# Step-0 maximum subtraction on the Vector engine at the end of projection: its operand and the semaphore it waits on

A Trainium2 kernel in raw Bass, reviewed for correctness before it was run.

## The reference

~~~python
import numpy as np
import jax
import jax.numpy as jnp
def _softmax(x, axis=-1):
    return jax.nn.softmax(x, axis=axis)
def _gelu(x):
    return jax.nn.gelu(x, approximate=True)
def _silu(x):
    return jax.nn.silu(x)
def _sigmoid(x):
    return jax.nn.sigmoid(x)
def _layernorm(x, axis=-1, eps=1e-5):
    m = jnp.mean(x, axis=axis, keepdims=True)
    v = jnp.var(x, axis=axis, keepdims=True)
    return (x - m) / jnp.sqrt(v + eps)
def _scatter_add(tgt, idx, src, axis=0):
    return tgt.at[idx].add(src)
def _segment_sum(src, seg, n):
    return jax.ops.segment_sum(src, seg, n)
kernel_name = 'mk_conv_seq_d1_conv_nchw256_136b67'
def setup_inputs(seed: int = 0):
    np.random.seed(seed)
    _w = jnp.asarray
    def _rec_inputs():
        import jax
        import jax.numpy as jnp
        _gk = jax.random.key(seed)
        x = -0.0002928 + 1 * jax.random.normal(jax.random.fold_in(_gk, 1), (4, 256, 64, 64), jnp.float32)
        return x
    x = _rec_inputs()
    def _L0_conv_setup():
        import jax, jax.numpy as jnp
        import numpy as np
        B, C, H, W = (4, 256, 64, 64)
        CK = C // 8
        key = jax.random.key(seed)
        ks = jax.random.split(key, 9)
        s = 0.02
        return {'x': jax.random.normal(ks[0], (B, C, H, W), dtype=jnp.float32), 'Wq': jax.random.normal(ks[1], (CK, C), dtype=jnp.float32) * s, 'bq': jnp.zeros((CK,), dtype=jnp.float32), 'Wk': jax.random.normal(ks[2], (CK, C), dtype=jnp.float32) * s, 'bk': jnp.zeros((CK,), dtype=jnp.float32), 'Wv': jax.random.normal(ks[3], (C, C), dtype=jnp.float32) * s, 'bv': jnp.zeros((C,), dtype=jnp.float32), 'gamma': jnp.asarray(0.01, dtype=jnp.float32), 'Wf': jax.random.normal(ks[4], (C, 2 * C), dtype=jnp.float32) * s, 'bf': jnp.zeros((C,), dtype=jnp.float32)}
    _L0_conv_all = _L0_conv_setup()
    _L0_conv_in = {k: v for k, v in _L0_conv_all.items() if k in ('Wq', 'bq', 'Wk', 'bk', 'Wv', 'bv', 'gamma', 'Wf', 'bf', )}
    del _L0_conv_all
    return {
        "x": x,
        "L0_conv_Wq": _L0_conv_in["Wq"],
        "L0_conv_bq": _L0_conv_in["bq"],
        "L0_conv_Wk": _L0_conv_in["Wk"],
        "L0_conv_bk": _L0_conv_in["bk"],
        "L0_conv_Wv": _L0_conv_in["Wv"],
        "L0_conv_bv": _L0_conv_in["bv"],
        "L0_conv_gamma": _L0_conv_in["gamma"],
        "L0_conv_Wf": _L0_conv_in["Wf"],
        "L0_conv_bf": _L0_conv_in["bf"],
    }
def reference(x, L0_conv_Wq, L0_conv_bq, L0_conv_Wk, L0_conv_bk, L0_conv_Wv, L0_conv_bv, L0_conv_gamma, L0_conv_Wf, L0_conv_bf):
    import jax
    import jax.numpy as jnp
    def _L0_conv_ref(x, Wq, bq, Wk, bk, Wv, bv, gamma, Wf, bf):
        import jax, jax.numpy as jnp
        import numpy as np
        B, C, H, W = (4, 256, 64, 64)
        CK = C // 8
        b, c, h, w = x.shape
        n = h * w
        xf = x.reshape(b, c, n)
        q = jnp.einsum('oc,bcn->bon', Wq, xf) + bq[None, :, None]
        k = jnp.einsum('oc,bcn->bon', Wk, xf) + bk[None, :, None]
        v = jnp.einsum('oc,bcn->bon', Wv, xf) + bv[None, :, None]
        d_k = q.shape[1]
        att = jnp.einsum('bdi,bdj->bij', q, k) / jnp.sqrt(jnp.asarray(d_k, x.dtype))
        att = jax.nn.softmax(att, axis=-1)
        out = jnp.einsum('bcj,bij->bci', v, att).reshape(b, c, h, w)
        out = gamma * out
        cat = jnp.concatenate([out, x], axis=1)
        fused = jnp.einsum('oc,bchw->bohw', Wf, cat) + bf[None, :, None, None]
        return fused
    def _gn(v, G=32, eps=1e-5):
        B_, C_, H_, W_ = v.shape
        g = v.reshape(B_, G, C_ // G, H_, W_)
        m = jnp.mean(g, axis=(2, 3, 4), keepdims=True)
        s = jnp.var(g, axis=(2, 3, 4), keepdims=True)
        return ((g - m) / jnp.sqrt(s + eps)).reshape(v.shape)
    def _ln_c(v, eps=1e-6):
        m = jnp.mean(v, axis=1, keepdims=True)
        s = jnp.var(v, axis=1, keepdims=True)
        return (v - m) / jnp.sqrt(s + eps)
    def _ln_t(v, eps=1e-5):
        m = jnp.mean(v, axis=-1, keepdims=True)
        s = jnp.var(v, axis=-1, keepdims=True)
        return (v - m) / jnp.sqrt(s + eps)
    def _to_tokens(v):
        B_, C_, H_, W_ = v.shape
        return v.reshape(B_, C_, H_ * W_).transpose(0, 2, 1)
    def _from_tokens(t, like):
        B_, C_, H_, W_ = like.shape
        return t.transpose(0, 2, 1).reshape(B_, C_, H_, W_)
    x = _L0_conv_ref(x, L0_conv_Wq, L0_conv_bq, L0_conv_Wk, L0_conv_bk, L0_conv_Wv, L0_conv_bv, L0_conv_gamma, L0_conv_Wf, L0_conv_bf)
    return x
_drawn_inputs = setup_inputs
def setup_inputs(seed=0):
    import zlib
    import numpy as np
    out = dict(_drawn_inputs(seed))
    spreads = {'L0_conv_bq': (0.0, 2.0),
     'L0_conv_bk': (0.0, 2.0),
     'L0_conv_bv': (0.0, 2.0),
     'L0_conv_bf': (0.0, 0.1)}
    factors = {'L0_conv_Wq': 25.934, 'L0_conv_Wk': 25.584, 'L0_conv_Wv': 25.517}
    for name, (base, spread) in spreads.items():
        noise = np.random.default_rng([zlib.crc32(name.encode()), seed]).standard_normal(out[name].shape)
        drawn = base * np.exp(spread * noise) if base else spread * noise
        out[name] = jnp.asarray(drawn.astype(out[name].dtype))
    for name, factor in factors.items():
        out[name] = (out[name] * factor).astype(out[name].dtype)
    return out
~~~

## The kernel before

This version failed with a data race:

~~~text
PsumBankConflict: PSUM bank conflict (core 0): Activation READ(ps_t) and the earlier DVE READ(ps_t) both use PSUM bank 5, partitions 0-31, and nothing orders them: the earlier instruction is DVE instruction #71 and engine Activation is only synchronized with DVE instructions through #68. Two engines may not access one 2048-byte PSUM bank within the same 32-partition quadrant at the same time, reads included and whether or not their bytes overlap (here partitions 0-127 on DVE and 0-127 on Activation): the bank is one single-ported RAM per partition and the hardware does not arbitrate. On trn2 the NEFF runs to completion and NRT reports TRAINIUM_NC_ERROR_TYPE_PSUM_COLLISION (NRT_EXEC_COMPLETED_WITH_ERR, code 1004), a colliding read can return corrupted data and a colliding Activation or DVE write is mostly dropped; measured for every pairing of a PE write, an Activation read or write and a DVE read or write in one block, clean across quadrants and across banks. Order the two with a semaphore wait, or put them on different banks. (neuron-cc's scheduler fences such pairs, in a pass concourse does not run; Tile serializes the accesses to each PSUM bank.)
Prior Instruction I-8145 : DVE TensorTensor wait:S[m_ready]>=1 out=[dt.float32@raw_set:[[12288, 128], [1, 1024]]] in=[dt.float32@raw_set:[[12288, 128], [1, 1024]], dt.float32@ps_t_set+256:[[512, 128], [0, 4], [1, 256]]] op=AluOpType.subtract  update:S[sub0_done]++1
[cut]
~~~

~~~python
import concourse.bass as bass
from concourse import mybir
from contextlib import ExitStack
F32 = mybir.dt.float32
F32R = mybir.dt.float32r
ALU = mybir.AluOpType
ACT = mybir.ActivationFunctionType
AX_X = mybir.AxisListType.X
P = 128
W = 512
def attention_conv(nc, x, wkqT, wv, wf1T, wf2T, vectors, out):
    IMAGES, C_IN, N = x.shape
    CK = wkqT.shape[1] // 2
    VECTORS = vectors.shape[1]
    KT = C_IN // P
    CHUNKS = N // W
    JT = N // P
    JC = W // P
    I = 256
    BLOCKS = N // I
    IT = I // P
    JQ = 4
    QUADS = JT // JQ
    STEPS = BLOCKS * QUADS
    SLOTS = 12
    AHEAD = 12
    HALVES = 2 * STEPS
    BANKS = 3
    CV = C_IN + 2
    OUTS = 3
    R3 = 3 * CK
    SCALE = float(CK) ** -0.5
    assert C_IN == KT * P == 2 * P and R3 == 96 and CHUNKS == 8 and BLOCKS == 16 and QUADS == 8 and OUTS == 3
    BETWEEN = {4: 8, 5: 9, 6: 10, 7: 11}
    MADE = {q: k for k, q in enumerate((0, 1, 2, 3, 8, 4, 9, 5, 10, 6, 7, 11))}
    USES = [len(range(r, BLOCKS, OUTS)) for r in range(OUTS)]
    x_v = x.rearrange("b (k p) n -> b p k n", p=P)
    out_v = out.rearrange("b (k p) n -> b p k n", p=P)
    conv_d = nc.dram_tensor("conv_d", (IMAGES, C_IN, N), F32, kind="Internal").ap()
    conv_v = conv_d.rearrange("b (k p) n -> b p k n", p=P)
    with ExitStack() as ctx:
        def sb(name, shape, dt):
            return ctx.enter_context(nc.sbuf_tensor(name, shape, dt))
        def sem(name):
            return ctx.enter_context(nc.semaphore(name))
        keys = sb("keys", [R3, N], F32R)
        queries = sb("queries", [R3, N], F32R)
        val_hi = sb("val_hi", [P, JT, CV], F32R)
        val_lo = sb("val_lo", [P, JT, C_IN], F32R)
        raw = sb("raw", [P, SLOTS, JQ, I], F32)
        hi = sb("hi", [P, 2, JQ * I], F32R)
        lo = sb("lo", [P, 2, JQ * I], F32R)
        xf = sb("xf", [P, 2, KT, W], F32)
        conv_st = sb("conv_st", [P, KT, W], F32)
        result = sb("result", [P, OUTS, KT, I], F32)
        o_norm = sb("o_norm", [P, IT, C_IN], F32)
        top = sb("top", [P, 2, JQ, I], F32)
        top_m = sb("top_m", [P, OUTS, I], F32)
        top_j = sb("top_j", [P, I], F32)
        top_col = sb("top_col", [P, IT], F32)
        top_wide = sb("top_wide", [P, IT, P], F32)
        inv = sb("inv", [P, IT], F32)
        ident = sb("ident", [P, P], F32)
        wvf_hi = sb("wvf_hi", [P, KT, C_IN], F32R)
        wvf_lo = sb("wvf_lo", [P, KT, C_IN], F32R)
        wf2_hi = sb("wf2_hi", [P, KT, C_IN], F32R)
        wf2_lo = sb("wf2_lo", [P, KT, C_IN], F32R)
        wkq_hi = sb("wkq_hi", [P, KT, 4, CK], F32R)
        wkq_lo = sb("wkq_lo", [P, KT, 4, CK], F32R)
        kq = sb("kq", [P, W], F32R)
        place_k = sb("place_k", [P, R3], F32R)
        place_q = sb("place_q", [P, R3], F32R)
        vec = sb("vec", [P, VECTORS], F32)
        bias = sb("bias", [P, KT], F32)
        bv_c, bf_c, gam = vec[:, 0:KT], vec[:, KT:2 * KT], vec[:, 2 * KT:2 * KT + 1]
        bkq = vec[:, 2 * KT + 1:2 * KT + 2]
        wv_raw = raw[:, 8, 0:2]
        wf1_raw = raw[:, 8, 2:4]
        wf2_raw = raw[:, 9, 0:2]
        wkq_raw = raw[:, 9, 2, 0:KT * 2 * CK].rearrange("p (k n) -> p k n", k=KT)
        ps_s = ctx.enter_context(nc.psum_tensor("ps_s", [P, BANKS, 2, I], F32))
        ps_p = ctx.enter_context(nc.psum_tensor("ps_p", [P, 2, W], F32))
        ps_t = ctx.enter_context(nc.psum_tensor("ps_t", [P, W], F32))
        ps_o = ctx.enter_context(nc.psum_tensor("ps_o", [P, 2, W], F32))
        wkq_loaded, wvf_loaded, wf2_loaded = sem("wkq_loaded"), sem("wvf_loaded"), sem("wf2_loaded")
        vec_loaded = sem("vec_loaded")
        wkq_hi_done, wf2_hi_done, wvf_hi_done = sem("wkq_hi_done"), sem("wf2_hi_done"), sem("wvf_hi_done")
        wkq_split, wf2_split, wvf_split = sem("wkq_split"), sem("wf2_split"), sem("wvf_split")
        wvf_ready, id_zeroed, id_made, ones_done = sem("wvf_ready"), sem("id_zeroed"), sem("id_made"), sem("ones_done")
        x_loaded = [sem(f"x_loaded{i}") for i in range(2)]
        x_hi_done, x_split = sem("x_hi_done"), sem("x_split")
        kq_ready, kq_hi_done, kq_split = sem("kq_ready"), sem("kq_hi_done"), sem("kq_split")
        k_placed, q_placed, k_out, q_out = sem("k_placed"), sem("q_placed"), sem("k_out"), sem("q_out")
        conv_ready, conv_done = sem("conv_ready"), sem("conv_done")
        conv_stored = [sem(f"conv_stored{i}") for i in range(2)]
        v_ready, v_hi_done, v_free = sem("v_ready"), sem("v_hi_done"), sem("v_free")
        s_ready, raw_done, max_done = sem("s_ready"), sem("raw_done"), sem("max_done")
        top_j_done, top_t_ready, top_col_done = sem("top_j_done"), sem("top_t_ready"), sem("top_col_done")
        top_wide_done, m_ready = sem("top_wide_done"), sem("m_ready")
        m_done, sub0_done = sem("m_done"), sem("sub0_done")
        sub_done, hi_done, p_done, lo_done, pv_done = (
            sem("sub_done"), sem("hi_done"), sem("p_done"), sem("lo_done"), sem("pv_done"))
        o_half_ready = sem("o_half_ready")
        inv_done, o_scaled, o_turned, finished = sem("inv_done"), sem("o_scaled"), sem("o_turned"), sem("finished")
        conv_loaded = [sem(f"conv_loaded{i}") for i in range(OUTS)]
        stored = [sem(f"stored{i}") for i in range(OUTS)]
        def span(c):
            return slice(c * W, (c + 1) * W)
        def snap(eng, value):
            return value if isinstance(value, int) else eng.snap(value)
        def images(eng, project, attend, finish_last):
            def project_image(b, first):
                for c in range(CHUNKS):
                    project(b, c, first)
            def attend_image(b, last_image):
                attend(b, 0, 0, last_image)
                with eng.Fori(0, 4) as t:
                    for k in range(1, 4):
                        attend(b, t * 3 + k, k % 3, last_image)
                for n in range(13, BLOCKS):
                    attend(b, n, n % 3, last_image)
            project_image(0, True)
            with eng.Fori(0, IMAGES - 1) as b:
                attend_image(b, False)
                project_image(b + 1, False)
            attend_image(IMAGES - 1, True)
            finish_last(IMAGES)
        block = ctx.enter_context(nc.Block())
        @block.sync
        def _(sp):
            def load_x(b, c):
                sp.dma_start(xf[:, c % 2], x_v[bass.ds(b, 1), :, :, span(c)].rearrange(
                    "b p k n -> p (b k) n")).then_inc(x_loaded[c % 2], 16)
            def store_conv(b, c):
                for ot in range(KT):
                    sp.wait_ge(conv_done, b * (2 * CHUNKS) + (2 * c + ot + 1))
                    sp.dma_start(conv_v[bass.ds(b, 1), :, ot, span(c)].rearrange("b p n -> p (b n)"),
                                 conv_st[:, ot]).then_inc(conv_stored[ot], 16)
            def load_conv(b, n):
                sp.dma_start(result[:, n % OUTS], conv_v[bass.ds(b, 1), :, :, n * I:(n + 1) * I].rearrange(
                    "b p k n -> p (b k) n")).then_inc(conv_loaded[n % OUTS], 16)
            def store(b, n):
                sp.wait_ge(finished, b * BLOCKS + (n + 1))
                sp.dma_start(out_v[bass.ds(b, 1), :, :, n * I:(n + 1) * I].rearrange("b p k n -> p (b k) n"),
                             result[:, n % OUTS]).then_inc(stored[n % OUTS], 16)
            def project_image(b):
                for c in range(CHUNKS):
                    if c + 2 < CHUNKS:
                        sp.wait_ge(x_split, b * CHUNKS + (c + 1))
                        load_x(b, c + 2)
                    store_conv(b, c)
            def attend_image(b, last_image):
                if not last_image:
                    for c in range(2):
                        sp.wait_ge(x_split, b * CHUNKS + (CHUNKS - 1 + c))
                        load_x(b + 1, c)
                for i in range(2):
                    sp.wait_ge(conv_stored[i], b * (16 * CHUNKS) + 16 * CHUNKS)
                for n in range(OUTS):
                    load_conv(b, n)
                all_stored = [snap(sp, b * (16 * uses) + 16 * uses) for uses in USES]
                for n in range(BLOCKS):
                    store(b, n)
                    if n + OUTS < BLOCKS:
                        sp.wait_ge(stored[n % OUTS], b * (16 * USES[n % OUTS]) + 16 * (n // OUTS + 1))
                        load_conv(b, n + OUTS)
                for i in range(OUTS):
                    sp.wait_ge(stored[i], all_stored[i])
            load_x(0, 0)
            sp.dma_start(vec[:], vectors).then_inc(vec_loaded, 16)
            sp.dma_start(wf2_raw, wf2T.rearrange("(k p) n -> p k n", p=P)).then_inc(wf2_loaded, 16)
            sp.dma_start(wv_raw, wv.rearrange("(k p) n -> p k n", p=P)).then_inc(wvf_loaded, 16)
            sp.dma_start(wf1_raw, wf1T.rearrange("(k p) n -> p k n", p=P)).then_inc(wvf_loaded, 16)
            load_x(0, 1)
            project_image(0)
            with sp.Fori(0, IMAGES - 1) as b:
                attend_image(b, False)
                project_image(b + 1)
            attend_image(IMAGES - 1, True)
        @block.tensor
        def _(pe):
            def fold_weights():
                pe.wait_ge(wvf_loaded, 32)
                pe.wait_ge(vec_loaded, 16)
                for ct in range(KT):
                    for k in range(KT):
                        nc.tensor.matmul(ps_o[:, ct, 0:C_IN], wv_raw[:, k, ct * P:(ct + 1) * P], wf1_raw[:, k, :],
                                         start=(k == 0), stop=(k == KT - 1))
                for ot in range(KT):
                    for k in range(KT):
                        last = nc.tensor.matmul(ps_s[:, 0, ot, 0:1], wf1_raw[:, k, ot * P:(ot + 1) * P], bv_c[:, k:k + 1],
                                                start=(k == 0), stop=(k == KT - 1))
                last.then_inc(wvf_ready, 1)
            def product3(dst, a_hi, a_lo, b_hi, b_lo, halfway=None):
                terms = [(a, b, k) for k in range(KT) for a, b in ((a_hi, b_hi), (a_hi, b_lo), (a_lo, b_hi))]
                for i, (a, b, k) in enumerate(terms):
                    if i == len(terms) // 2 and halfway:
                        halfway()
                    last = nc.tensor.matmul(dst, a(k), b(k), start=(i == 0), stop=(i == len(terms) - 1))
                return last
            def x_hi(c):
                return hi[:, c % 2].rearrange("p (k n) -> p k n", k=KT)
            def x_lo(c):
                return lo[:, c % 2].rearrange("p (k n) -> p k n", k=KT)
            def scores(base, made, bank, jq, n):
                for half in range(2):
                    h = 2 * made + half
                    if not isinstance(h, int) or h >= BANKS:
                        pe.wait_ge(max_done, base + (h - 2))
                    for jl in range(2):
                        j = jq * JQ + 2 * half + jl
                        last = nc.tensor.matmul(ps_s[:, (bank + half) % BANKS, jl], keys[:, j * P:(j + 1) * P],
                                                queries[:, bass.ds(n * I, I)], start=True, stop=True)
                    last.then_inc(s_ready, 1)
            def turn_top(B, done):
                if done is not None:
                    pe.wait_ge(finished, done)
                pe.wait_ge(top_j_done, B + 1)
                for i in range(IT):
                    last = nc.tensor.transpose(ps_t[:, i * P:(i + 1) * P], top_j[:, i * P:(i + 1) * P], ident[:])
                last.then_inc(top_t_ready, 1)
            def spread_top(B):
                pe.wait_ge(top_wide_done, B + 1)
                for i in range(IT):
                    last = nc.tensor.transpose(ps_t[:, I + i * P:I + (i + 1) * P], top_wide[:, i], ident[:])
                last.then_inc(m_ready, 1)
            def turn_out(B):
                pe.wait_ge(o_scaled, B * IT)
                for i in range(IT):
                    for k in range(KT):
                        last = nc.tensor.transpose(ps_t[:, k * I + i * P:k * I + (i + 1) * P],
                                                   o_norm[:, i, k * P:(k + 1) * P], ident[:])
                last.then_inc(o_turned, 1)
            def project(b, c, first):
                C = snap(pe, b * CHUNKS + c)
                start = first and c == 0
                finishing = not first and c == 0
                last_chunk = c == CHUNKS - 1
                def project_kq(c, C):
                    pe.wait_ge(x_split, C + 1)
                    product3(ps_p[:, 0], lambda k: wkq_hi[:, k], lambda k: wkq_lo[:, k],
                             lambda k: x_hi(c)[:, k, :], lambda k: x_lo(c)[:, k, :]).then_inc(kq_ready, 1)
                def place_kq():
                    pe.wait_ge(kq_split, C + 1)
                    nc.tensor.matmul(ps_p[0:R3, 0], place_k[:], kq[:], start=True, stop=True).then_inc(k_placed, 1)
                    if not start:
                        pe.wait_ge(conv_done, C * 2)
                    nc.tensor.matmul(ps_p[0:R3, 1], place_q[:], kq[:], start=True, stop=True).then_inc(q_placed, 1)
                def convolve(dst, ot, halfway=None):
                    product3(dst, lambda k: wf2_hi[:, k, ot * P:(ot + 1) * P],
                             lambda k: wf2_lo[:, k, ot * P:(ot + 1) * P],
                             lambda k: x_hi(c)[:, k, :], lambda k: x_lo(c)[:, k, :], halfway).then_inc(conv_ready, 1)
                def project_values(j):
                    if j % 2 == 0:
                        pe.wait_ge(v_free, C * 2 + (j // 2 + 1))
                    last = product3(ps_o[:, j // 2, (j % 2) * C_IN:(j % 2 + 1) * C_IN],
                                    lambda k: x_hi(c)[:, k, j * P:(j + 1) * P], lambda k: x_lo(c)[:, k, j * P:(j + 1) * P],
                                    lambda k: wvf_hi[:, k], lambda k: wvf_lo[:, k])
                    if j % 2:
                        last.then_inc(v_ready, 1)
                def early_scores(q):
                    scores(b * HALVES, MADE[q], 2 * MADE[q] % BANKS, q % QUADS, q // QUADS)
                if last_chunk:
                    place_kq()
                    project_values(0)
                    pe.wait_ge(k_out, C + 1)
                    early_scores(c)
                    project_values(1)
                    convolve(ps_p[:, 0], 0)
                    project_values(2)
                    project_values(3)
                    turn_top(b * BLOCKS, None)
                    early_scores(BETWEEN[c])
                    pe.wait_ge(q_out, C + 1)
                    convolve(ps_p[:, 1], 1, lambda: spread_top(b * BLOCKS))
                    return
                if start:
                    pe.wait_ge(wkq_split, 1)
                elif finishing:
                    pe.wait_ge(lo_done, b * STEPS)
                else:
                    pe.wait_ge(k_out, C)
                project_kq(c, C)
                if start:
                    fold_weights()
                    pe.wait_ge(wvf_split, 1)
                    pe.wait_ge(ones_done, 1)
                if finishing:
                    turn_out(b * BLOCKS)
                project_values(0)
                project_values(1)
                if start:
                    pe.wait_ge(wf2_split, 1)
                elif finishing:
                    pe.wait_ge(finished, b * BLOCKS)
                else:
                    pe.wait_ge(conv_done, C * 2)
                convolve(ps_t[:], 0, place_kq)
                project_values(2)
                project_values(3)
                pe.wait_ge(k_out, C + 1)
                if c == CHUNKS - 2:
                    project_kq(c + 1, C + 1)
                if c in BETWEEN:
                    early_scores(BETWEEN[c])
                pe.wait_ge(q_out, C + 1)
                convolve(ps_p[:, 1], 1)
                early_scores(c)
            def attend(b, n, r, last_image):
                B = snap(pe, b * BLOCKS + n)
                Q = snap(pe, B * QUADS)
                H = snap(pe, Q * 2)
                first, last_block = isinstance(n, int) and n == 0, isinstance(n, int) and n == BLOCKS - 1
                def scores_ahead(t):
                    if isinstance(n, int) and n * QUADS + t + AHEAD >= STEPS:
                        return
                    a = t + AHEAD
                    for half in range(2):
                        pe.wait_ge(max_done, H + (2 * a + half - 2))
                        for jl in range(2):
                            j = a % QUADS * JQ + 2 * half + jl
                            last = nc.tensor.matmul(ps_s[:, (2 * (QUADS * r + a) + half) % BANKS, jl],
                                                    keys[:, j * P:(j + 1) * P],
                                                    queries[:, bass.ds((n + a // QUADS) * I, I)], start=True, stop=True)
                        last.then_inc(s_ready, 1)
                def values(t, i, v, p, width, opens, closes):
                    for jl in range(JQ):
                        j = t * JQ + jl
                        last = nc.tensor.matmul(ps_o[:, i, 0:width], p[:, t % 2, jl * I + i * P:jl * I + (i + 1) * P],
                                                v[:, j, 0:width], start=opens and jl == 0, stop=closes and jl == JQ - 1,
                                                skip_group_check=True)
                    return last
                def lead(t, i):
                    if t == 0:
                        if first:
                            pe.wait_ge(v_free, b * (2 * CHUNKS) + (2 * CHUNKS + 1 + i))
                        else:
                            pe.wait_ge(o_scaled, B * IT + (i + 1 - IT))
                    values(t, i, val_hi, hi, CV, t == 0, False)
                    values(t, i, val_lo, hi, C_IN, False, False)
                def trail(t, i):
                    last = values(t, i, val_hi, lo, CV, False, t == QUADS - 1)
                    if i == IT - 1:
                        last.then_inc(pv_done, 1)
                    elif t == QUADS - 1:
                        last.then_inc(o_half_ready, 1)
                for t in range(QUADS):
                    pe.wait_ge(hi_done, Q + (t + 1))
                    lead(t, 0)
                    if t == 0:
                        scores_ahead(t)
                        pe.wait_ge(lo_done, Q + (t + 1))
                        trail(t, 0)
                        lead(t, 1)
                        trail(t, 1)
                    elif t == QUADS - 1:
                        pe.wait_ge(lo_done, Q + (t + 1))
                        trail(t, 0)
                        scores_ahead(t)
                        lead(t, 1)
                        trail(t, 1)
                    else:
                        lead(t, 1)
                        if t == 1 and not first:
                            pe.wait_ge(m_done, B + 1)
                            turn_out(B)
                        if t == 5 and not last_block:
                            spread_top(B + 1)
                        scores_ahead(t)
                        pe.wait_ge(lo_done, Q + (t + 1))
                        trail(t, 0)
                        trail(t, 1)
                        if t == 4 and not last_block:
                            turn_top(B + 1, None if first else B)
            def finish_last(b):
                turn_out(b * BLOCKS)
            images(pe, project, attend, finish_last)
        @block.scalar
        def _(act):
            act.dma_start(wkq_raw, wkqT.rearrange("(k p) n -> p k n", p=P)).then_inc(wkq_loaded, 16)
            act.wait_ge(id_made, 1)
            nc.scalar.activation(inv[:, 0:1], ident[:, 0:1], ACT.Exp)
            act.wait_ge(wkq_loaded, 16)
            nc.scalar.activation(wkq_hi[:].rearrange("p k (r u) c -> p k r (u c)", r=2),
                                 wkq_raw.unsqueeze(2).broadcast_to((P, KT, 2, 2 * CK)), ACT.Copy).then_inc(wkq_hi_done, 1)
            def split_x(b, c):
                act.wait_ge(x_loaded[c % 2], b * (8 * CHUNKS) + 16 * (c // 2 + 1))
                nc.scalar.activation(hi[:, c % 2], xf[:, c % 2].rearrange("p k n -> p (k n)"),
                                     ACT.Copy).then_inc(x_hi_done, 1)
            def keep_scores(base, made, bank, slot):
                for half in range(2):
                    act.wait_ge(s_ready, base + (2 * made + half + 1))
                    nc.scalar.activation(raw[:, slot, 2 * half:2 * half + 2], ps_s[:, (bank + half) % BANKS],
                                         ACT.Copy).then_inc(raw_done, 1)
            def keep_top(B, r):
                act.wait_ge(m_ready, B + 1)
                nc.scalar.activation(top_m[:, r], ps_t[:, I:2 * I], ACT.Copy).then_inc(m_done, 1)
            def project(b, c, first):
                C = snap(act, b * CHUNKS + c)
                start = first and c == 0
                finishing = not first and c == 0
                last_chunk = c == CHUNKS - 1
                def kq_hi(C):
                    act.wait_ge(kq_ready, C + 1)
                    nc.scalar.activation(kq[:], ps_p[:, 0], ACT.Identity, bias=bkq).then_inc(kq_hi_done, 1)
                def keys_out():
                    act.wait_ge(k_placed, C + 1)
                    nc.scalar.activation(keys[:, span(c)], ps_p[0:R3, 0], ACT.Copy).then_inc(k_out, 1)
                def queries_out():
                    act.wait_ge(q_placed, C + 1)
                    nc.scalar.activation(queries[:, span(c)], ps_p[0:R3, 1], ACT.Copy).then_inc(q_out, 1)
                def conv_out(src, ot):
                    act.wait_ge(conv_ready, C * 2 + (ot + 1))
                    if not start:
                        act.wait_ge(conv_stored[ot], C * 16)
                    nc.scalar.activation(conv_st[:, ot], src, ACT.Identity, bias=bias[:, ot:ot + 1]).then_inc(conv_done, 1)
                def values_out(h):
                    act.wait_ge(v_ready, C * 2 + (h + 1))
                    nc.scalar.activation(val_hi[:, c * JC + 2 * h:c * JC + 2 * h + 2, 0:C_IN],
                                         ps_o[:, h].rearrange("p (j c) -> p j c", j=2), ACT.Copy).then_inc(v_hi_done, 1)
                def early_scores(q):
                    keep_scores(b * HALVES, MADE[q], 2 * MADE[q] % BANKS, q)
                if last_chunk:
                    keys_out()
                    queries_out()
                    early_scores(c)
                    values_out(0)
                    conv_out(ps_p[:, 0], 0)
                    values_out(1)
                    early_scores(BETWEEN[c])
                    keep_top(b * BLOCKS, 0)
                    conv_out(ps_p[:, 1], 1)
                    act.wait_ge(sub0_done, b + 1)
                    exponentials(b * STEPS, 0, 0)
                    return
                if start:
                    split_x(0, 0)
                    act.wait_ge(wf2_loaded, 16)
                    nc.scalar.activation(wf2_hi[:], wf2_raw, ACT.Copy).then_inc(wf2_hi_done, 1)
                    act.wait_ge(vec_loaded, 16)
                kq_hi(C)
                if start:
                    act.wait_ge(wvf_ready, 1)
                    nc.scalar.activation(wvf_hi[:], ps_o[:, :, 0:C_IN], ACT.Copy, scale=gam).then_inc(wvf_hi_done, 1)
                    act.wait_ge(wvf_split, 1)
                if finishing:
                    act.wait_ge(pv_done, b * STEPS)
                elif not start:
                    act.wait_ge(conv_ready, C * 2)
                split_x(b, c + 1)
                values_out(0)
                keys_out()
                queries_out()
                conv_out(ps_t[:], 0)
                values_out(1)
                if c == CHUNKS - 2:
                    kq_hi(C + 1)
                if c in BETWEEN:
                    early_scores(BETWEEN[c])
                conv_out(ps_p[:, 1], 1)
                early_scores(c)
            def exponentials(Q, t, slot):
                p = t % 2
                nc.scalar.activation(hi[:, p], raw[:, slot].rearrange("p j i -> p (j i)"), ACT.Exp,
                                     scale=SCALE).then_inc(hi_done, 1)
                if not (isinstance(Q, int) and Q + t == 0):
                    act.wait_ge(lo_done, Q + t)
                nc.scalar.activation(ps_p[:].rearrange("p h n -> p (h n)"), raw[:, slot].rearrange("p j i -> p (j i)"),
                                     ACT.Exp, scale=SCALE).then_inc(p_done, 1)
            def attend(b, n, r, last_image):
                B = snap(act, b * BLOCKS + n)
                Q = snap(act, B * QUADS)
                H = snap(act, Q * 2)
                first, last_block = isinstance(n, int) and n == 0, isinstance(n, int) and n == BLOCKS - 1
                for t in range(QUADS):
                    if t < QUADS - 1 or not last_block:
                        if first and t == 0:
                            act.wait_ge(conv_ready, b * (2 * CHUNKS) + 2 * CHUNKS)
                        else:
                            act.wait_ge(pv_done, Q + t)
                        act.wait_ge(sub_done, Q + (t + 2))
                        exponentials(Q, t + 1, (QUADS * r + t + 1) % SLOTS)
                    elif not last_image:
                        act.wait_ge(pv_done, Q + t)
                        split_x(b + 1, 0)
                    if t == 5 and not last_block:
                        keep_top(B + 1, (r + 1) % OUTS)
                    if not (isinstance(n, int) and n * QUADS + t + AHEAD >= STEPS):
                        keep_scores(H, t + AHEAD, 2 * (QUADS * r + t + AHEAD) % BANKS, (QUADS * r + t) % SLOTS)
            images(act, project, attend, lambda b: None)
        @block.vector
        def _(dve):
            nc.vector.memset(val_hi[:, :, C_IN:CV].bitcast(F32), 1.0).then_inc(ones_done, 1)
            dve.wait_ge(wkq_hi_done, 1)
            nc.vector.tensor_tensor(wkq_lo[:].rearrange("p k (r u) c -> p k r (u c)", r=2),
                                    wkq_raw.unsqueeze(2).broadcast_to((P, KT, 2, 2 * CK)),
                                    wkq_hi[:].bitcast(F32).rearrange("p k (r u) c -> p k r (u c)", r=2),
                                    ALU.subtract).then_inc(wkq_split, 1)
            def setup_constants():
                for g, (from_k, from_q) in enumerate([(0, 1), (0, 3), (2, 1)]):
                    s = slice(g * CK, (g + 1) * CK)
                    nc.vector.tensor_copy(place_k[:, s], ident[:, from_k * CK:(from_k + 1) * CK])
                    nc.vector.tensor_copy(place_q[:, s], ident[:, from_q * CK:(from_q + 1) * CK])
            def setup_wf2():
                dve.wait_ge(wf2_hi_done, 1)
                nc.vector.tensor_tensor(wf2_lo[:], wf2_raw, wf2_hi[:].bitcast(F32), ALU.subtract).then_inc(wf2_split, 1)
            def setup_values():
                dve.wait_ge(wvf_hi_done, 1)
                nc.vector.scalar_tensor_tensor(wvf_lo[:], ps_o[:, :, 0:C_IN], gam, wvf_hi[:].bitcast(F32),
                                               ALU.mult, ALU.subtract)
                nc.vector.scalar_tensor_tensor(bias[:], ps_s[:, 0, 0:KT, 0], gam, bf_c, ALU.mult, ALU.add).then_inc(wvf_split, 1)
            dve.sem_inc(v_free, 2)
            def split_x(C, c):
                dve.wait_ge(x_hi_done, C + 1)
                nc.vector.tensor_tensor(lo[:, c % 2], xf[:, c % 2].rearrange("p k n -> p (k n)"), hi[:, c % 2].bitcast(F32),
                                        ALU.subtract).then_inc(x_split, 1)
            def fold_scores(base, made, bank, old, new):
                for half in range(2):
                    h = 2 * made + half
                    j2 = slice(2 * half, 2 * half + 2)
                    scores = ps_s[:, (bank + half) % BANKS]
                    dve.wait_ge(raw_done, base + (h + 1))
                    if old is None:
                        nc.vector.tensor_copy(top[:, new, j2], scores).then_inc(max_done, 1)
                    else:
                        dve.wait_ge(max_done, base + (h - 1))
                        nc.vector.tensor_tensor(top[:, new, j2], scores, top[:, old, j2], ALU.max).then_inc(max_done, 1)
            def reduce_top(folded):
                dve.wait_ge(max_done, folded)
                nc.vector.tensor_reduce(top_j[:].unsqueeze(2), top[:, 0].rearrange("p j i -> p i j"), AX_X,
                                        ALU.max).then_inc(top_j_done, 1)
            def widen_top(B):
                dve.wait_ge(top_t_ready, B + 1)
                turned = ps_t[:, 0:I].rearrange("p (i j) -> p i j", i=IT)
                nc.vector.tensor_reduce(top_col[:].unsqueeze(2), turned, AX_X, ALU.max).then_inc(top_col_done, 1)
                dve.wait_ge(top_col_done, B + 1)
                nc.vector.tensor_tensor(top_wide[:], turned, top_col[:].unsqueeze(2).broadcast_to((P, IT, P)),
                                        ALU.max).then_inc(top_wide_done, 1)
            def subtract_first(B):
                dve.wait_ge(m_ready, B + 1)
                nc.vector.tensor_tensor(raw[:, 0], raw[:, 0], ps_t[:, I:2 * I].unsqueeze(1).broadcast_to((P, JQ, I)),
                                        ALU.subtract).then_inc(sub0_done, 1)
            def split_p(Q, t):
                dve.wait_ge(p_done, Q + (t + 1))
                nc.vector.tensor_tensor(lo[:, t % 2], ps_p[:].rearrange("p h n -> p (h n)"), hi[:, t % 2].bitcast(F32),
                                        ALU.subtract).then_inc(lo_done, 1)
            def normalise(B, i, first=False):
                if i == 0:
                    dve.wait_ge(o_half_ready, B + 1)
                else:
                    dve.wait_ge(pv_done, B * QUADS + QUADS)
                nc.vector.reciprocal(inv[:, i:i + 1], ps_o[:, i, C_IN:C_IN + 1]).then_inc(inv_done, 1)
                dve.wait_ge(inv_done, B * IT + (i + 1))
                if i == 0 and not first:
                    dve.wait_ge(o_turned, B)
                nc.vector.tensor_scalar(o_norm[:, i], ps_o[:, i, 0:C_IN], inv[:, i:i + 1], None,
                                        ALU.mult).then_inc(o_scaled, 1)
            def add_conv(B, r, loaded):
                dve.wait_ge(o_turned, B + 1)
                dve.wait_ge(conv_loaded[r], loaded)
                nc.vector.tensor_tensor(result[:, r], ps_t[:].rearrange("p (k n) -> p k n", k=KT), result[:, r],
                                        ALU.add).then_inc(finished, 1)
            def finish_image(b):
                normalise(b * BLOCKS - 1, 1)
                add_conv(b * BLOCKS - 1, 0, b * (16 * USES[0]))
            def project(b, c, first):
                C = snap(dve, b * CHUNKS + c)
                start = first and c == 0
                finishing = not first and c == 0
                last_chunk = c == CHUNKS - 1
                def kq_lo(C):
                    dve.wait_ge(kq_hi_done, C + 1)
                    tail = kq[2 * CK:4 * CK]
                    nc.vector.scalar_tensor_tensor(tail, ps_p[2 * CK:4 * CK, 0], bkq[2 * CK:4 * CK], tail.bitcast(F32),
                                                   ALU.add, ALU.subtract).then_inc(kq_split, 1)
                def values_lo(h):
                    dve.wait_ge(v_hi_done, C * 2 + (h + 1))
                    j2 = slice(c * JC + 2 * h, c * JC + 2 * h + 2)
                    nc.vector.tensor_tensor(val_lo[:, j2, :], ps_o[:, h].rearrange("p (j c) -> p j c", j=2),
                                            val_hi[:, j2, 0:C_IN].bitcast(F32), ALU.subtract).then_inc(v_free, 1)
                def early_scores(q):
                    fold_scores(b * HALVES, MADE[q], 2 * MADE[q] % BANKS, None if q % QUADS == 0 else q // QUADS, q // QUADS)
                if last_chunk:
                    early_scores(c)
                    values_lo(0)
                    reduce_top(b * HALVES + 2 * MADE[c] + 2)
                    values_lo(1)
                    widen_top(b * BLOCKS)
                    early_scores(BETWEEN[c])
                    subtract_first(b * BLOCKS)
                    split_p(b * STEPS, 0)
                    return
                if start:
                    split_x(0, 0)
                    setup_wf2()
                    dve.wait_ge(id_made, 1)
                    setup_constants()
                if finishing:
                    normalise(b * BLOCKS - 1, 1)
                kq_lo(C)
                if start:
                    setup_values()
                if finishing:
                    add_conv(b * BLOCKS - 1, 0, b * (16 * USES[0]))
                split_x(C + 1, c + 1)
                values_lo(0)
                values_lo(1)
                if c == CHUNKS - 2:
                    kq_lo(C + 1)
                if c in BETWEEN:
                    early_scores(BETWEEN[c])
                early_scores(c)
            def attend(b, n, r, last_image):
                B = snap(dve, b * BLOCKS + n)
                Q = snap(dve, B * QUADS)
                H = snap(dve, Q * 2)
                first, last_block = isinstance(n, int) and n == 0, isinstance(n, int) and n == BLOCKS - 1
                for t in range(QUADS):
                    if t == 0 and not first:
                        normalise(B - 1, 1)
                    if t == 2 and not first:
                        before = (r + OUTS - 1) % OUTS
                        use = (n - 1) // OUTS if isinstance(n, int) else (n - 1 - before) // OUTS
                        add_conv(B - 1, before, b * (16 * USES[before]) + (use * 16 + 16))
                    if t == 4 and not last_block:
                        reduce_top(H + 2 * 2 * QUADS)
                    if t == 5 and not last_block:
                        widen_top(B + 1)
                    if t == QUADS - 1:
                        normalise(B, 0, first)
                    if t < QUADS - 1 or not last_block:
                        split_p(Q, t + 1)
                    elif not last_image:
                        split_x(snap(dve, b * CHUNKS + CHUNKS), 0)
                    if not (isinstance(n, int) and n * QUADS + t + AHEAD >= STEPS):
                        q = (t + AHEAD) % QUADS
                        old = None if q == 0 else 1 if first and t == 0 else 0
                        fold_scores(H, t + AHEAD, 2 * (QUADS * r + t + AHEAD) % BANKS, old, 0)
            images(dve, project, attend, finish_image)
        @block.gpsimd
        def _(pool):
            nc.gpsimd.memset(ident[:], 0.0).then_inc(id_zeroed, 1)
            pool.wait_ge(id_zeroed, 1)
            nc.gpsimd.affine_select(out=ident[:], in_=ident[:], compare_op=ALU.not_equal, fill=1.0, base=0,
                                    pattern=[[-1, P]], channel_multiplier=1).then_inc(id_made, 1)
            def subtract_top(r, slot):
                nc.gpsimd.tensor_tensor(raw[:, slot], raw[:, slot], top_m[:, r].unsqueeze(1).broadcast_to((P, JQ, I)),
                                        ALU.subtract).then_inc(sub_done, 1)
            def project(b, c, first):
                if c == CHUNKS - 1:
                    pool.wait_ge(m_done, b * BLOCKS + 1)
                    pool.sem_inc(sub_done, 1)
                    subtract_top(0, 1)
            def attend(b, n, r, last_image):
                B = snap(pool, b * BLOCKS + n)
                last_block = isinstance(n, int) and n == BLOCKS - 1
                for t in range(QUADS):
                    slot = (QUADS * r + t + 2) % SLOTS
                    if t < QUADS - 2:
                        subtract_top(r, slot)
                    elif not last_block:
                        if t == QUADS - 2:
                            pool.wait_ge(m_done, B + 2)
                        subtract_top((r + 1) % OUTS, slot)
            images(pool, project, attend, lambda b: None)
def kernel(**inputs):
    import numpy as np
    import concourse.bacc as bacc
    from concourse.bass_utils import run_bass_kernel_spmd
    x = np.asarray(inputs["x"])
    images, c, h, w = x.shape
    arg = {name.removeprefix("L0_conv_"): np.asarray(a) for name, a in inputs.items()}
    vectors = np.zeros((P, 2 * (c // P) + 2), np.float32)
    vectors[:, 0:c // P] = arg["bv"].reshape(-1, P).T
    vectors[:, c // P:2 * (c // P)] = arg["bf"].reshape(-1, P).T
    vectors[:, -2] = arg["gamma"]
    vectors[:, -1] = np.concatenate([arg["bk"], arg["bq"], arg["bk"], arg["bq"]])
    arrays = {
        "x": x.reshape(images, c, h * w),
        "wkqT": np.concatenate([arg["Wk"], arg["Wq"]]).T,
        "wv": arg["Wv"],
        "wf1T": arg["Wf"][:, :c].T, "wf2T": arg["Wf"][:, c:].T,
        "vectors": vectors,
    }
    arrays = {name: np.ascontiguousarray(a) for name, a in arrays.items()}
    nc = bacc.Bacc("TRN2", target_bir_lowering=False, num_devices=1)
    args = [nc.dram_tensor(name, a.shape, mybir.dt.from_np(a.dtype), kind="ExternalInput").ap()
            for name, a in arrays.items()]
    out = nc.dram_tensor("out", (images, c, h * w), F32, kind="ExternalOutput").ap()
    attention_conv(nc, *args, out)
    result = run_bass_kernel_spmd(nc, [arrays], core_ids=[0])
    return result.results[0]["out"].reshape(images, c, h, w)
~~~

## The change

At the end of an image's projection, the Vector engine subtracts the column maximum from the first quad of scores, so that the Scalar engine can start its exponentials without waiting for GpSimd. The maximum is now taken from the SBUF copy `top_m[:, 0]` that the Scalar engine writes in `keep_top`, after a wait on `m_done`. Only the Scalar engine then reads the spread maximum out of PSUM bank 5, so the two engines no longer share that bank at this point.

~~~diff
--- before.py
+++ after.py
@@ -536,10 +536,10 @@
                 dve.wait_ge(top_col_done, B + 1)
                 nc.vector.tensor_tensor(top_wide[:], turned, top_col[:].unsqueeze(2).broadcast_to((P, IT, P)),
                                         ALU.max).then_inc(top_wide_done, 1)
             def subtract_first(B):
-                dve.wait_ge(m_ready, B + 1)
-                nc.vector.tensor_tensor(raw[:, 0], raw[:, 0], ps_t[:, I:2 * I].unsqueeze(1).broadcast_to((P, JQ, I)),
+                dve.wait_ge(m_done, B + 1)
+                nc.vector.tensor_tensor(raw[:, 0], raw[:, 0], top_m[:, 0].unsqueeze(1).broadcast_to((P, JQ, I)),
                                         ALU.subtract).then_inc(sub0_done, 1)
             def split_p(Q, t):
                 dve.wait_ge(p_done, Q + (t + 1))
                 nc.vector.tensor_tensor(lo[:, t % 2], ps_p[:].rearrange("p h n -> p (h n)"), hi[:, t % 2].bitcast(F32),
~~~

## The check

The check is the build for the chip, then a run in the instruction-level simulator with its race detector on. The run must end, and the outputs must be finite and agree with the reference within bounds. The ways it can end:

A. it passes
B. a data race: two accesses to the same memory (SBUF, PSUM or DRAM) that nothing orders, a PSUM bank conflict among them
C. a semaphore race: a wait that different increments can meet, or an increment or clear that is not ordered with a wait and can change what the wait sees
D. deadlock or hang: instructions wait on each other for ever, whether the build finds the cycle, the simulator stops, or the run times out
E. NaN or inf turns up in an output or on the way
F. wrong values: finite, but they differ from the reference by more than the check allows
G. a read of memory that was never written or still holds another tile's data, or an access out of bounds
H. the build refuses the kernel: no space, an operand or instruction that the hardware rules do not allow, or a check of the builder such as low-precision accumulation
I. the chip stops the program with an error

## The review, before the run

**Bank 5 (`ps_t`), the earlier failure.**
- `m_ready` used to release both ACT's `keep_top` and DVE's subtraction. DVE's read is now `top_m[:, 0]`, in SBUF.
- The last-chunk chain is now linear. PE `turn_top` signals `top_t_ready`, and DVE `widen_top` signals `top_wide_done`. PE `spread_top` then signals `m_ready`, and ACT `keep_top` signals `m_done`.
- Before `turn_top`, `place_kq` waits `conv_done >= C * 2`, which covers ACT's chunk-6 read of `ps_t`.
- PE next touches `ps_t` in `turn_top` of block 0 at t=4. By then it has waited on `hi_done`, which ACT raises after `keep_top`.
- In later blocks `turn_out` waits `m_done >= B + 1`, and `turn_top` waits `finished >= B`. In the next image's chunk 0, `convolve(ps_t[:], 0, place_kq)` follows `finished >= b * BLOCKS`.

**The new wait.** `m_done` rises once in the last chunk and once at t=5 of 15 blocks, so 16 per image. `dve.wait_ge(m_done, B + 1)` with B = 16b names exactly the last chunk's `keep_top`. All increments come from ACT in order.

**Deadlock.**
- `m_done` needs `spread_top`, which runs halfway through PE's last convolution and needs `widen_top`. DVE has issued `widen_top` before `subtract_first`.
- PE's `early_scores(11)` comes before that convolution and needs `max_done` at base+20 and base+21. DVE's `early_scores(7)` raises it to base+22.
- ACT waits on `sub0_done` only after `keep_top` and `conv_out`. No cycle exists.

**`top_m[:, 0]` reuse.** The next write is `keep_top` for block 3, at n=2, t=5. ACT has passed `act.wait_ge(sub0_done, b + 1)` long before. Pool's reads are covered by ACT's `sub_done` waits. DVE and Pool only read it together.

**`raw[:, 0]`.**
- ACT writes it in the early scores, and DVE has waited on `raw_done` beyond that. DVE subtracts in place, and ACT reads it after `sub0_done`.
- ACT refills slot 0 (step 12) after its own exponentials. Pool is past slot 1 at that time.

**`sub_done`.** Per image: `sem_inc` 1, slot 1 gives 1, 16 blocks × 6 = 96, and 15 × 2 = 30, which makes 128. The `sem_inc` follows a wait on `m_done`, which ACT raises only after waiting for all 128 of the previous image. ACT's first wait, Q+2, needs both new increments.

**`ps_p` and `hi`/`lo` handover to attention.**
- Step 0 writes `hi[:, 0]`, last read in chunk 6. It writes both `ps_p` banks after `conv_out(ps_p[:, 1], 1)`, which waited for the last convolution.
- Step 1 writes `hi[:, 1]` after `conv_ready` reaches 16(b+1).
- Later steps wait `pv_done >= s` for `hi` and `lo_done >= s+1` for `ps_p`, which is enough.

**`ps_s`, three banks.** Half 24 uses bank 0 and waits for 22 folds, so half 21 (bank 0) is finished. Half 25 uses bank 1 and waits for 23, so half 22 is finished. The first three halves of a later image skip the wait, but PE has already waited on `lo_done >= b * STEPS`, after those folds in DVE order.

**`ps_o`.** Block 0 waits on `v_free` at 16(b+1)+1 and +2. Later blocks wait on `o_scaled` at 2B−1 and 2B. DVE reads bank 6 after `o_half_ready` while PE works in bank 7.

**Image turnover.** `turn_out` waits for 32b scalings. ACT waits `pv_done` at 128b before rewriting `val_hi`. `USES[0]` = 6 matches the `conv_loaded` count for block 15.

**Shapes and numerics.** `top_m[:, 0].unsqueeze(1).broadcast_to((P, JQ, I))` is the form Pool already uses. All operands start at partition 0. The copy is fp32 to fp32, so the subtracted value is unchanged.

**Least trusted.** The attention loop and the later images' `finishing` path deserve the least trust. The shown failure stopped in the first image's projection, so it gives no evidence about them. No unordered pair was found there.

Chances: A 86%, B 5%, C 2%, D 3%, E 0.5%, F 2%, G 0.5%, H 0.5%, I 0.5%.

Forecast: A.

## The result

The version failed with a data race.

~~~text
RaceCondition: Single-core race (core 0)
WRITE(ps_p) without proper synchronization with prior op READ(ps_p) which is Activation instruction #94, but this WRITE is only synchronized with Activation instructions through #93.
Prior Instruction I-6147 : ACT Activation wait:S[conv_stored1]>=112 out=[dt.float32@conv_st_set+512:[[1024, 128], [1, 512]]] in=[dt.float32@ps_p_set+512:[[1024, 128], [1, 512]], dt.float32@bias_set+1:[[2, 128], [1, 1]], 1, 0] func=ActivationFunctionType.Identity  update:S[conv_done]++1
Current Instruction I-6150 : ACT Activation out=[dt.float32@ps_p_set:[[1024, 128], [1, 1024]]] in=[dt.float32@raw_set:[[12288, 128], [1, 1024]], 0, 0.1767766952966369, 0] func=ActivationFunctionType.Exp  update:S[p_done]++1
~~~

## The repair

A later version passed the same check. Against the failing version:

~~~diff
--- before.py
+++ after.py
@@ -137,6 +137,7 @@
                     sp.dma_start(conv_v[bass.ds(b, 1), :, ot, span(c)].rearrange("b p n -> p (b n)"),
                                  conv_st[:, ot]).then_inc(conv_stored[ot], 16)
             def load_conv(b, n):
+                sp.wait_ge(stored[n % OUTS], b * (16 * USES[n % OUTS]) + 16 * (n // OUTS + 1))
                 sp.dma_start(result[:, n % OUTS], conv_v[bass.ds(b, 1), :, :, n * I:(n + 1) * I].rearrange(
                     "b p k n -> p (b k) n")).then_inc(conv_loaded[n % OUTS], 16)
             def store(b, n):
@@ -158,14 +159,12 @@
                     sp.wait_ge(conv_stored[i], b * (16 * CHUNKS) + 16 * CHUNKS)
                 for n in range(OUTS):
                     load_conv(b, n)
-                all_stored = [snap(sp, b * (16 * uses) + 16 * uses) for uses in USES]
                 for n in range(BLOCKS):
                     store(b, n)
                     if n + OUTS < BLOCKS:
-                        sp.wait_ge(stored[n % OUTS], b * (16 * USES[n % OUTS]) + 16 * (n // OUTS + 1))
                         load_conv(b, n + OUTS)
-                for i in range(OUTS):
-                    sp.wait_ge(stored[i], all_stored[i])
+            for i in range(OUTS):
+                sp.sem_inc(stored[i], 16)
             load_x(0, 0)
             sp.dma_start(vec[:], vectors).then_inc(vec_loaded, 16)
             sp.dma_start(wf2_raw, wf2T.rearrange("(k p) n -> p k n", p=P)).then_inc(wf2_loaded, 16)
@@ -177,6 +176,8 @@
                 attend_image(b, False)
                 project_image(b + 1)
             attend_image(IMAGES - 1, True)
+            for i in range(OUTS):
+                sp.wait_ge(stored[i], IMAGES * (16 * USES[i]) + 16)
         @block.tensor
         def _(pe):
             def fold_weights():
@@ -430,6 +431,7 @@
                     early_scores(BETWEEN[c])
                     keep_top(b * BLOCKS, 0)
                     conv_out(ps_p[:, 1], 1)
+                    act.wait_ge(conv_done, C * 2 + 2)
                     act.wait_ge(sub0_done, b + 1)
                     exponentials(b * STEPS, 0, 0)
                     return
@@ -635,6 +637,8 @@
                     if not (isinstance(n, int) and n * QUADS + t + AHEAD >= STEPS):
                         q = (t + AHEAD) % QUADS
                         old = None if q == 0 else 1 if first and t == 0 else 0
+                        if q == 0:
+                            dve.wait_ge(top_j_done, B + 2)
                         fold_scores(H, t + AHEAD, 2 * (QUADS * r + t + AHEAD) % BANKS, old, 0)
             images(dve, project, attend, finish_image)
         @block.gpsimd
~~~

## Which parts matter

Each of these was run through the same check:

- the repair without its part at lines 140 to 140 (from `sp.dma_start(result[:, n % OUTS], conv_v[bass.ds(b, 1), :, :, n * I:(n`) of the failing version: passed the check
- the repair without its part at lines 161 to 161 (from `all_stored = [snap(sp, b * (16 * uses) + 16 * uses) for uses in USES]`) of the failing version: passed the check
- only the part of the repair at lines 433 to 433 (from `act.wait_ge(sub0_done, b + 1)`) of the failing version: failed with a data race ("RaceCondition: Single-core race (core 0) / WRITE(top) without proper synchronization with prior op READ(top) which is DVE instruction #85, but this WRITE is only synchronized with DVE instructions through #84. / Prior Instruction I-8222 : DVE TensorReduce wait:S[max_done]>=R[DVE_tmp_8216] out=[dt.float32@top_j_set:[[256, 128], [1, 256]]] in=[dt.float32@top_set:[[2048, 128], [1, 256], [256, 4]]] op=AluOpType.max axis=AxisListType.X  update:S[top_j_done]++1")
- the repair without its part at lines 180 to 180 (from `@block.tensor`) of the failing version: failed with a semaphore race ("SemaphoreRace: The program ends on core 0 but no engine of the core is ordered after these semaphore increments. Wait for each on core 0 before the program ends (a plain Pool drain also waits for Pool's own DMAs): /   semaphore $155 stored0: SP (I-539) (incremented it to 400) /   semaphore $156 stored1: SP (I-535) (incremented it to 336)")
- the repair without its part at lines 638 to 638 (from `fold_scores(H, t + AHEAD, 2 * (QUADS * r + t + AHEAD) % BANKS, old, 0)`) of the failing version: failed with a data race ("RaceCondition: Single-core race (core 0) / WRITE(top) without proper synchronization with prior op READ(top) which is DVE instruction #85, but this WRITE is only synchronized with DVE instructions through #84. / Prior Instruction I-8228 : DVE TensorReduce wait:S[max_done]>=R[DVE_tmp_8222] out=[dt.float32@top_j_set:[[256, 128], [1, 256]]] in=[dt.float32@top_set:[[2048, 128], [1, 256], [256, 4]]] op=AluOpType.max axis=AxisListType.X  update:S[top_j_done]++1")
- only the part of the repair at lines 140 to 140 (from `sp.dma_start(result[:, n % OUTS], conv_v[bass.ds(b, 1), :, :, n * I:(n`) of the failing version: failed with a data race, as before

## Why

The fault lies in the Scalar engine's code at the end of the last chunk:

`conv_out(ps_p[:, 1], 1)`
`act.wait_ge(sub0_done, b + 1)`
`exponentials(b * STEPS, 0, 0)`

`conv_out` reads the second bank of `ps_p`. The second activation in `exponentials` writes all of `ps_p`. Both run on the same engine, and no wait between them covers completion of the read.

The message fits this pair. The earlier instruction waits for `conv_stored1` to reach 112, which is `C * 16` with C = 7. It reads `ps_p_set+512` and raises `conv_done`. The later one is the Exp with scale 0.1767766952966369 that raises `p_done`.

"Only synchronized with Activation instructions through #93" follows from the one wait in between. `keep_top` raises `m_done`, `subtract_first` waits for it and raises `sub0_done`, and ACT waits for that. So the round trip leaves ACT at `keep_top`, one activation before `conv_out`.

The numbers agree if the opening `dma_start` counts as one instruction. It and two activations make 3. Chunk 0 gives 13, chunks 1 to 3 give 10 each, chunks 4 and 5 give 12 each, and chunk 6 gives 13, which makes 83. In chunk 7 `keep_top` is the tenth and `conv_out` the eleventh: #93 and #94. That the tool counts this way is inferred from the match.

No other wait helps. The Exp that writes `hi` carries no wait. For Q + t = 0 the `lo_done` wait is skipped. In later images it asks only for the previous image's last split. `conv_ready`, inside `conv_out`, orders PE's matmul before ACT's read and says nothing about when that read ends.

The change did not create this pair, which stands unaltered in the version before. That version stopped earlier, at the bank 5 conflict. The change removed that conflict and let the run go on.

The repairing line is `act.wait_ge(conv_done, C * 2 + 2)`. `conv_done` rises twice per chunk, so at C = 7 the target is 16, and the 16th increment belongs to the very read at issue. This is real ordering on completion, not a way round the check. Run alone, it moves the failure from `ps_p` to `top`.

That exposes a second fault of the same kind. At t = 4 `reduce_top` reads `top[:, 0]`. Later in the same step, where `q` is 0 and `old` is None, `fold_scores` copies new scores into it, both on DVE. The repair's `dve.wait_ge(top_j_done, B + 2)` orders them: projection supplies one increment per image and t = 4 of block n supplies number B + 2. Without this part the repair fails with the `top` race.

The `stored` lines have nothing to do with either race. The added wait in `load_conv` alone fails as before, and the repair passes without it. The repair also passes without removing the `all_stored` line. The closing waits after the last `attend_image` are needed by the repair itself: without them the check reports a semaphore race on `stored0` and `stored1`. The failing version had waits on `stored` at the end of each image, which the repair drops.

The smallest repair the evidence supports is the `conv_done` and `top_j_done` waits together, with the `stored` code left alone (not run). The runs do not settle whether that pair suffices.

## On a chip

Nothing shown settles whether this pair does harm on trn2: the stale accesses that the Trainium skill's page "VectorE: DVE Perf Modes" measured between consecutive same-engine instructions are reads after writes, while this is a write after a read on ScalarE with another activation in between. The PSUM collision error concerns two different engines, or two TensorE writes from different row tiles, and does not apply here. If the write did overtake the read, `conv_st` would receive exponentials in place of convolution sums.

## The review in hindsight

The forecast of A was wrong. The step that failed is: "It writes both `ps_p` banks after `conv_out(ps_p[:, 1], 1)`, which waited for the last convolution." It took ACT's program order as ordering, and it took a wait on PE's result as proof that ACT's own later read had ended.

The code showed otherwise. Following `sub0_done` back gives `m_done`, raised by `keep_top`, which stands before `conv_out`. ACT never waits on `conv_done`, the semaphore raised by the read in question. DVE, by contrast, waits on its own `inv_done`, `top_col_done` and `max_done`, a sign that this kernel needs same-engine waits.

The review traced bank 5 and the new `m_done` count correctly, and the run did get past that conflict.

It never listed `top`. "No unordered pair was found there" was said of the attention loop and the later images, yet the partial repair shows an unordered `reduce_top` and `fold_scores` pair on that buffer. Naming the attention loop among the least trusted places was fair, but the first failure came in the first image's projection.

## What to carry to other kernels

For every buffer that one engine reads and later writes again, find the wait between the two that covers completion of the read; in both races here, on ScalarE and on VectorE, program order did not satisfy the race detector. Follow each wait back to the instruction on this engine that it proves complete: a round trip through another engine covers only work up to the instruction that started it. When a change removes the first reported race, audit the code after that point afresh, since the run may never have reached it.
